# A change to a kernel

A Trainium2 kernel in raw Bass. Each change is traced through the code before it is run; then its result is given, and at the end why.

## The inputs

The reference program's inputs, by name, type and shape:

~~~text
x: float32 [32, 128, 128]
ctx_1024: float32 [32, 128, 128]
mask_Bx1xSxS2_if1: int32 [32, 1, 128, 128]
mask_BxS2_ik0: int32 [32, 128]
mask_BxS2xS_ik0: int32 [32, 128, 128]
L0_attn_WQ: float32 [128, 128]
L0_attn_WK: float32 [128, 128]
L0_attn_WV: float32 [128, 128]
L0_attn_WO: float32 [128, 128]
L0_xattn_w_q: float32 [128, 128]
L0_xattn_b_q: float32 [128]
L0_xattn_w_k: float32 [128, 128]
L0_xattn_b_k: float32 [128]
L0_xattn_w_v: float32 [128, 128]
L0_xattn_b_v: float32 [128]
L0_xattn_w_o: float32 [128, 128]
L0_xattn_b_o: float32 [128]
L0_ffn_Wg: float32 [128, 8]
L0_ffn_W1: float32 [8, 128, 256]
L0_ffn_W2: float32 [8, 256, 128]
L1_attn_slope_rate: float32 [8, 1, 1]
L1_attn_qkvu_w: float32 [512, 128]
L1_attn_qkvu_b: float32 [512]
L1_attn_out_w: float32 [128, 128]
L1_attn_out_b: float32 [128]
L1_attn_theta: float32 [8, 1, 16]
L1_ffn_expert_sel: float32 [64, 128]
L1_ffn_keys: float32 [64, 128, 128]
L1_ffn_values: float32 [64, 128, 128]
L2_attn_Wq: float32 [128, 128]
L2_attn_bq: float32 [128]
L2_attn_Wk: float32 [128, 128]
L2_attn_bk: float32 [128]
L2_attn_Wv: float32 [128, 128]
L2_attn_bv: float32 [128]
L2_attn_temperature: float32 [16, 1, 1]
L2_xattn_Wq: float32 [128, 128]
L2_xattn_bq: float32 [128]
L2_xattn_Wk: float32 [128, 128]
L2_xattn_bk: float32 [128]
L2_xattn_Wv: float32 [128, 128]
L2_xattn_bv: float32 [128]
L2_ffn_Wr: float32 [128, 8]
L2_ffn_Wi: float32 [8, 128, 128]
L2_ffn_Wo: float32 [8, 128, 128]
L3_attn_W_q: float32 [128, 128]
L3_attn_W_k: float32 [128, 128]
L3_attn_W_v: float32 [128, 128]
L3_attn_W_o: float32 [128, 128]
L3_attn_W_down_kv: float32 [128, 32]
L3_attn_W_up_k: float32 [32, 128]
L3_attn_W_up_v: float32 [32, 128]
L3_xattn_ln_w: float32 [128]
L3_xattn_ln_b: float32 [128]
L3_xattn_Wq: float32 [128, 512]
L3_xattn_Wkv: float32 [128, 1024]
L3_xattn_Wout: float32 [512, 128]
L3_ffn_w1: float32 [512, 128]
L3_ffn_b1: float32 [512]
L3_ffn_w2: float32 [128, 512]
L3_ffn_b2: float32 [128]
~~~

## The kernel

This version passes the check below. Parts that the changes do not touch are left out, as marked.

~~~python
import numpy as np
from contextlib import ExitStack
import concourse.bass as bass
import concourse.mybir as mybir
F32 = mybir.dt.float32
BF16 = mybir.dt.bfloat16
I32 = mybir.dt.int32
U32 = mybir.dt.uint32
ALU = mybir.AluOpType
ACT = mybir.ActivationFunctionType
AX = mybir.AxisListType.X
B, S, D = 32, 128, 128
G = 4
NG = B // G
GT = G * S
# ... lines 16 to 19 left out
ds = bass.ds
class Count:
    def __init__(self, sem):
        self.sem, self.base, self.per = sem, 0, 0
    def at(self, g, n):
        return self.sem, g * self.per + (self.base + n)
class Program:
# ... lines 27 to 33 left out
    def plan(self, **per):
        for name, n in per.items():
            self.count_of(name).per = n
        return [self.count_of(name) for name in per]
    def passed(self, passes):
        for s in self.counts.values():
            s.base += s.per * passes
            s.per = 0
def sb(p, ctx, name, shape, dt=F32):
    return ctx.enter_context(p.nc.sbuf_tensor(name, shape, dt))
class Chain:
    def __init__(self, eng, steps, g=0):
        self.eng, self.steps, self.g, self.n = eng, steps, g, 0
    def __call__(self, instruction):
        self.n += 1
        instruction.then_inc(self.steps.sem, 1)
        self.eng.wait_ge(*self.steps.at(self.g, self.n))
    def ends(self):
        assert self.n == self.steps.per, (self.steps.sem, self.n, self.steps.per)
def load_all(p):
    nc, ctx, ins = p.nc, p.ctx, p.inputs
    p.x = sb(p, ctx, "x_res", [128, B * D])
# ... lines 56 to 61 left out
    p.bank = [ctx.enter_context(nc.psum_tensor(f"bank{i}", [128, GT], F32)) for i in range(8)]
    p.w = {}
    def weight(name, shape, src=None):
        p.w[name] = sb(p, ctx, "w_" + name, shape)
        return p.w[name], ins[src or name]
# ... lines 67 to 74 left out
    rows = {"L0_xattn_b_v": 128, "L0_xattn_b_o": 128, "L1_attn_out_b": 128, "L2_attn_bk": 128,
            "L2_attn_bv": 128, "L2_xattn_bv": 128, "L3_ffn_b1": 512, "L3_ffn_b2": 128}
    for n, width in rows.items():
# ... lines 78 to 104 left out
    x_in, w_in, ones_m = (p.count_of(n) for n in ("x_in", "weights_in", "constant_steps"))
    with nc.Block(no_gpsimd_drain=True) as block:
        @block.sync
        def _(sp):
            for i in range(4):
                sp.dma_start(p.x[:, i * 1024:(i + 1) * 1024], ins["x"][:, i * 1024:(i + 1) * 1024]).then_inc(x_in.sem, 16)
            for t, src in loads:
                sp.dma_start(t[:], src).then_inc(w_in.sem, 16)
            sp.wait_ge(w_in.sem, 16 * len(loads))
        @block.gpsimd
        def _(pool):
# ... lines 116 to 120 left out
            for j in range(QUADS):
                rows = p.head_mask[32 * j:32 * j + 32, :]
                then(nc.gpsimd.affine_select(out=rows, in_=rows, compare_op=ALU.is_ge, fill=0.0, base=0,
                                             pattern=[[-HD, PER]], channel_multiplier=1))
                then(nc.gpsimd.affine_select(out=rows, in_=rows, compare_op=ALU.is_ge, fill=0.0, base=HD - 1,
                                             pattern=[[HD, PER]], channel_multiplier=-1))
        @block.vector
        def _(dve):
# ... lines 129 to 131 left out
            for b in range(B):
                nc.vector.bn_stats(p.stats[:, b, :], p.x[:, b * D:(b + 1) * D])
def norm_rows(p, name, again=None):
# ... lines 135 to 137 left out
    with ExitStack() as ctx:
        a, b, var, y, h, mean, root, veps = (
            sb(p, ctx, f"{name}_norm_{k}", [128, B]) for k in ("a", "b", "var", "y", "h", "mean", "root", "veps"))
        with nc.Block(no_gpsimd_drain=True) as block:
# ... lines 142 to 147 left out
            def _(dve):
# ... lines 149 to 162 left out
                then(v.tensor_scalar(b[:], b[:], 1.0 / D, None, ALU.mult))
# ... lines 164 to 178 left out
def rows_of_x(p, g, b, n=1):
    return p.x[:, ds(g * (G * D) + b * D, n * D)]
def normalise(p, dve, g, xn, xn_ready):
    for b in range(G):
        one = ds(g * G + b, 1)
        p.nc.vector.tensor_scalar(xn[:, b * D:(b + 1) * D], rows_of_x(p, g, b), p.rstd[:, one], p.shift[:, one],
                                  ALU.mult, ALU.add).then_inc(xn_ready.sem, 1)
def transpose_xn(p, pe, g, xn, xn_ready, bank, xnT_psum):
    for b in range(G):
        pe.wait_ge(*xn_ready.at(g, b + 1))
        last = p.nc.tensor.transpose(bank[:, b * S:(b + 1) * S], xn[:, b * D:(b + 1) * D], p.ident[:])
    last.then_inc(xnT_psum.sem, 1)
def row_statistics(p, dve, g, x_done):
    dve.wait_ge(*x_done.at(g, 1))
    for b in range(G):
        p.nc.vector.bn_stats(p.stats[:, ds(g * G + b, 1), :].rearrange("p a s -> p (a s)"), rows_of_x(p, g, b))
def batch(b):
    return slice(b * S, (b + 1) * S)
UNITS = 4 * G
def all_groups(eng, units):
    units(0, 0, UNITS, True, False)
    with eng.Fori(0, NG // 2 - 1) as i:
# ... lines 201 to 206 left out
def attention16(p, name, w_q, w_k, w_v, w_o=None, cross=False, b_q=None, b_k=None, b_v=None, b_o=None,
                scale=1.0, causal=False, where_mask=False, key_mask=False, decay=False):
    nc, ins = p.nc, p.inputs
    norm_rows(p, name)
    U = UNITS
    (xn_ready, xnT_psum, xnT_ready, q_psum, k_psum, v_psum, q_ready, k_ready, kmask_ready, v_ready, s_psum, max_ready,
     p_ready, t_psum, pt_ready, av_psum, r_ready, rT_psum, rT_ready, oT_ready, y_psum, x_done) = p.plan(
        xn_ready=G, xnT_psum=1, xnT_ready=1, q_psum=1, k_psum=1, v_psum=1, q_ready=1, k_ready=1, kmask_ready=U,
        v_ready=1, s_psum=U, max_ready=U, p_ready=U, t_psum=U, pt_ready=U, av_psum=G, r_ready=G,
        rT_psum=1, rT_ready=1, oT_ready=1, y_psum=1, x_done=1)
    ctx_in, mask_in, mask_ready, prep_ready = p.plan(ctx_in=16 * cross, mask_in=16 * (key_mask + 2 * where_mask),
                                                     mask_ready=(key_mask or 2 * where_mask), stage_prepared=0)
    raw_max, decayed, floor_steps, e_in, e_ready, z_psum, z_ready, ze_ready, sum_ready = p.plan(
# ... lines 220 to 222 left out
    r_steps, bias_added = p.plan(reciprocal_steps=G, bias_added=bool(b_o))
    w = p.w
    S_BANK, T_BANK, M_BANK, O_BANK = p.bank[0:4], p.bank[4:6], p.bank[6], p.bank[7]
    masked = causal or where_mask or key_mask
    with ExitStack() as ctx:
# ... lines 228 to 242 left out
        if where_mask:
# ... lines 244 to 246 left out
            z, ze = t("masked_v", [128, 2, GT]), t("masked_v_scaled", [128, G, D])
# ... lines 248 to 280 left out
        with nc.Block(no_gpsimd_drain=True) as block:
            if cross:
                @block.sync
                def _(sp):
                    def load(g):
                        sp.dma_start(ctxT[:], ins["ctx_T"][:, ds(g * GT, GT)]).then_inc(ctx_in.sem, 16)
                        if key_mask:
                            sp.dma_start(mask_q[:], ins["key_mask"].rearrange("(a b) k -> a b k", a=1)[:, ds(g * G, G), :]
                                         .to_broadcast([128, G, S])).then_inc(mask_in.sem, 16)
                        if where_mask:
                            sp.dma_start(mask_q[:].rearrange("p b k -> p (b k)"), ins["mask_qk"][:, ds(g * GT, GT)]).then_inc(mask_in.sem, 16)
                            sp.dma_start(mask_k[:], ins["mask_kq"][:, ds(g * GT, GT)]).then_inc(mask_in.sem, 16)
                    load(0)
                    with sp.Fori(1, NG) as g:
                        sp.wait_ge(*s_psum.at(g - 1, 1))
                        load(g)
# ... lines 297 to 324 left out
            def _(pe):
# ... lines 326 to 348 left out
                def values(g, a, b, first):
# ... lines 350 to 393 left out
                def outputs(g):
# ... lines 395 to 400 left out
                    last.then_inc(y_psum.sem, 1)
                def units(g, a, steps, first, last):
# ... lines 403 to 405 left out
                    for u in range(steps or AFTER):
# ... lines 407 to 412 left out
                        if u % 4 == 2 and not (first and u < 6) and not (not steps and u > 2):
                            h, ha, hu = before(g, a, u, 6)
                            values(h, ha, hu // 4, first)
# ... lines 416 to 468 left out
            def _(dve):
# ... lines 470 to 557 left out
                def add_output(g):
                    if b_o:
                        dve.wait_ge(*bias_added.at(g, 1))
                    dve.wait_ge(*y_psum.at(g, 1))
# ... lines 562 to 594 left out
class Router:
    def __init__(self, p, ctx, name, experts, kept, sigmoid=False, renormalise=False):
# ... lines 597 to 603 left out
        self.steps, self.logits_psum, self.logits_ready, self.scores_ready = p.plan(
# ... lines 605 to 618 left out
    def vector(self, dve, g, bank, gates, gates_ready):
# ... lines 620 to 651 left out
        for i in range(k):
            out = gates if i == 0 else self.part
            then(v.tensor_tensor(out[:], number, wide(self.where_f[:, :, i], n), ALU.is_equal))
            if i == 0:
                then(v.tensor_tensor(gates[:], gates[:], wide(self.top[:, :, 0], n), ALU.mult))
            else:
                then(v.tensor_tensor(self.part[:], self.part[:], wide(self.top[:, :, i], n), ALU.mult))
                last = v.tensor_tensor(gates[:], gates[:], self.part[:], ALU.add)
                if i < k - 1:
                    then(last)
        last.then_inc(gates_ready.sem, 1)
        then.ends()
def ffn_squared_relu(p, name):
    nc, ins, w = p.nc, p.inputs, p.w
    E, HALVES = 8, 2
    norm_rows(p, name)
    (xn_ready, xnT_psum, xnT_ready, h_psum, relu_ready, h_ready, y_psum, added, gates_ready, x_done) = p.plan(
        xn_ready=G, xnT_psum=1, xnT_ready=1, h_psum=E * HALVES, relu_ready=E * HALVES, h_ready=E * HALVES,
        y_psum=E, expert_added=E, gates_ready=1, x_done=1)
    w_in, prep = p.plan(expert_weights_in=0, stage_prepared=0)
    H_BANK, Y_BANK, L_BANK, M_BANK = p.bank[0:4], p.bank[4:6], p.bank[7], p.bank[6]
    with ExitStack() as ctx:
        t = lambda k, shape, dt=F32: sb(p, ctx, f"{name}_{k}", shape, dt)
        xn, xnT = front(p, name, ctx)
        w1, w2 = t("w1", [128, E, HALVES * 128]), t("w2", [128, E, HALVES, D])
        relu, h = t("relu", [128, 2, GT]), t("h", [128, 4, GT])
        gates = t("gates", [128, G, E])
        router = Router(p, ctx, name, E, 2, renormalise=True)
        with nc.Block(no_gpsimd_drain=True) as block:
            @block.sync
            def _(sp):
                sp.dma_start(w1[:], ins["L0_ffn_W1"]).then_inc(w_in.sem, 16)
                sp.dma_start(w2[:], ins["L0_ffn_W2"]).then_inc(w_in.sem, 16)
            @block.gpsimd
            def _(pool):
                Chain(pool, prep)(router.prepare(pool, prep))
                pool.wait_ge(*w_in.at(0, 32))
        prep.base += 1
        w_in.base += 32
        with nc.Block(no_gpsimd_drain=True) as block:
            @block.tensor
            def _(pe):
                mm = nc.tensor.matmul
                def up(g, e, a):
                    n = 2 * e + a
                    if n >= 4:
                        pe.wait_ge(*relu_ready.at(g, n - 3))
                    mm(H_BANK[n % 4][:], lhsT=w1[:, e, 128 * a:128 * a + 128], rhs=xnT[:], start=True, stop=True)\
                        .then_inc(h_psum.sem, 1)
                def down(g, e):
                    pe.wait_ge(*h_ready.at(g, 2 * e + 2))
                    if e >= 2:
                        pe.wait_ge(*added.at(g, e - 1))
                    for b in range(G):
                        for a in range(HALVES):
                            last = mm(Y_BANK[e % 2][:, batch(b)], lhsT=h[:, (2 * e + a) % 4, batch(b)], rhs=w2[:, e, a, :],
                                      start=(a == 0), stop=(a == 1))
                    last.then_inc(y_psum.sem, 1)
                with pe.Fori(0, NG) as g:
# ... lines 711 to 713 left out
                    for e in range(E):
                        up(g, e, 0)
                        up(g, e, 1)
                        if e:
                            down(g, e - 1)
                    down(g, E - 1)
            @block.scalar
            def _(act):
                nc.scalar.preload_act_table(ACT.Exp)
                with act.Fori(0, NG) as g:
# ... lines 724 to 726 left out
                    for n in range(E * HALVES):
                        act.wait_ge(*h_psum.at(g, n + 1))
                        if n >= 2:
                            act.wait_ge(*h_ready.at(g, n - 1))
                        nc.scalar.activation(relu[:, n % 2, :], H_BANK[n % 4][:], ACT.Relu).then_inc(relu_ready.sem, 1)
            @block.vector
            def _(dve):
                v = nc.vector
                def add_expert(g, e):
                    dve.wait_ge(*y_psum.at(g, e + 1))
                    if e:
                        dve.wait_ge(*added.at(g, e))
                    for b in range(G):
                        last = v.scalar_tensor_tensor(rows_of_x(p, g, b), Y_BANK[e % 2][:, batch(b)], gates[:, b, e:e + 1],
                                                      rows_of_x(p, g, b), ALU.mult, ALU.add)
                    last.then_inc(added.sem, 1)
                    if e == E - 1:
                        dve.wait_ge(*added.at(g, E))
                        v.tensor_copy(gates[:, 0, 0:1], gates[:, 0, 0:1]).then_inc(x_done.sem, 1)
                with dve.Fori(0, NG) as g:
                    normalise(p, dve, g, xn, xn_ready)
                    router.vector(dve, g, L_BANK, gates, gates_ready)
                    dve.wait_ge(*gates_ready.at(g, 1))
                    for n in range(E * HALVES):
                        dve.wait_ge(*relu_ready.at(g, n + 1))
                        if n >= 4:
                            dve.wait_ge(*y_psum.at(g, n // 2 - 1))
# ... lines 754 to 756 left out
                    add_expert(g, E - 1)
                    row_statistics(p, dve, g, x_done)
        p.passed(NG)
def ffn_linear_experts(p, name):
    nc, ins, w = p.nc, p.inputs, p.w
    E = 8
    norm_rows(p, name)
    xn_ready, xnT_psum, xnT_ready, y_psum, added, gates_ready, x_done = p.plan(
        xn_ready=G, xnT_psum=1, xnT_ready=1, y_psum=2 * G, expert_added=2 * G * 4, gates_ready=1, x_done=1)
    w_in, prep, product, copied = p.plan(expert_weights_in=0, stage_prepared=0, product_psum=0, product_ready=0)
    Y_BANK, L_BANK, M_BANK = p.bank[0:4], p.bank[7], p.bank[6]
    ORDER = [(0, 0), (1, 0), (0, 1), (1, 1), (2, 0), (3, 0), (2, 1), (3, 1)]
    with ExitStack() as ctx:
        t = lambda k, shape, dt=F32: sb(p, ctx, f"{name}_{k}", shape, dt)
        xn, xnT = front(p, name, ctx)
        wi, wo, wio = t("wiT", [128, E, 128]), t("wo", [128, E, D]), t("wio", [128, E, D])
        gates = t("gates", [128, G, E])
        router = Router(p, ctx, name, E, 2)
        with nc.Block(no_gpsimd_drain=True) as block:
            @block.sync
            def _(sp):
                sp.dma_start(wi[:], ins["L2_ffn_WiT"]).then_inc(w_in.sem, 16)
                sp.dma_start(wo[:], ins["L2_ffn_Wo"]).then_inc(w_in.sem, 16)
# ... lines 780 to 783 left out
            def _(pe):
                pe.wait_ge(*w_in.at(0, 32))
                for e in range(E):
# ... lines 787 to 794 left out
        w_in.base += 32
        product.base += 1
        with nc.Block(no_gpsimd_drain=True) as block:
            @block.tensor
            def _(pe):
                with pe.Fori(0, NG) as g:
# ... lines 801 to 803 left out
                    for n in range(2 * G):
                        b, i = ORDER[n]
                        if n >= 4:
                            pe.wait_ge(*added.at(g, 8 * ((n - 4) // 2) + 8))
                        nc.tensor.matmul(Y_BANK[(2 * b + i) % 4][:], lhsT=xnT[:, batch(b)],
                                         rhs=wio[:, 4 * i:4 * i + 4, :].rearrange("p e d -> p (e d)"),
                                         start=True, stop=True).then_inc(y_psum.sem, 1)
            @block.scalar
            def _(act):
                nc.scalar.preload_act_table(ACT.Exp)
                with act.Fori(0, NG) as g:
                    act.wait_ge(*xnT_psum.at(g, 1))
                    nc.scalar.activation(xnT[:], M_BANK[:], ACT.Copy).then_inc(xnT_ready.sem, 1)
                    router.scalar(act, g)
            @block.vector
            def _(dve):
                v = nc.vector
                with dve.Fori(0, NG) as g:
                    normalise(p, dve, g, xn, xn_ready)
                    router.vector(dve, g, L_BANK, gates, gates_ready)
                    dve.wait_ge(*gates_ready.at(g, 1))
                    n = 0
                    for n0 in (0, 4):
                        for i in range(2):
                            for e in range(4):
                                for b in (n0 // 2, n0 // 2 + 1):
                                    y = 2 * b + i
                                    if e == 0:
                                        dve.wait_ge(*y_psum.at(g, ORDER.index((b, i)) + 1))
                                    if n >= 2:
                                        dve.wait_ge(*added.at(g, n - 1))
                                    v.scalar_tensor_tensor(rows_of_x(p, g, b), Y_BANK[y % 4][:, batch(e)],
                                                           gates[:, b, 4 * i + e:4 * i + e + 1], rows_of_x(p, g, b),
                                                           ALU.mult, ALU.add).then_inc(added.sem, 1)
                                    n += 1
                    dve.wait_ge(*added.at(g, n))
                    v.tensor_copy(gates[:, 0, 0:1], gates[:, 0, 0:1]).then_inc(x_done.sem, 1)
                    row_statistics(p, dve, g, x_done)
        p.passed(NG)
def ffn_sigmoid_experts(p, name):
    nc, ins, w = p.nc, p.inputs, p.w
    E = 64
    norm_rows(p, name)
    xn_ready, xnT_psum, xnT_ready, gates_ready = p.plan(xn_ready=G, xnT_psum=1, xnT_ready=1, gates_ready=1)
    prep, = p.plan(stage_prepared=0)
    H_BANK, Y_BANK, L_BANK, M_BANK = p.bank[0:4], p.bank[4:8], p.bank[7], p.bank[6]
    with ExitStack() as ctx:
        t = lambda k, shape, dt=F32: sb(p, ctx, f"{name}_{k}", shape, dt)
        xn, xnT_now = front(p, name, ctx)
        gates_now = t("gates_now", [128, G, E])
        xnT, gates = t("xnT_all", [128, B * S]), t("gates", [128, B, E])
        keys, values = t("keys", [128, 2, 128]), t("values", [128, 2, D])
        relu = t("relu", [128, 4, GT])
        gate_now = t("gate_pair", [128, 2, B])
        router = Router(p, ctx, name, E, 4, sigmoid=True)
        with nc.Block(no_gpsimd_drain=True) as block:
            @block.gpsimd
            def _(pool):
                Chain(pool, prep)(router.prepare(pool, prep))
        prep.base += 1
        with nc.Block(no_gpsimd_drain=True) as block:
            @block.tensor
            def _(pe):
                with pe.Fori(0, NG) as g:
                    transpose_xn(p, pe, g, xn, xn_ready, M_BANK, xnT_psum)
                    pe.wait_ge(*xnT_ready.at(g, 1))
                    router.tensor(pe, g, xnT_now, w["L1_ffn_sel"], L_BANK)
            @block.scalar
            def _(act):
                nc.scalar.preload_act_table(ACT.Sigmoid)
                with act.Fori(0, NG) as g:
                    act.wait_ge(*xnT_psum.at(g, 1))
                    nc.scalar.activation(xnT_now[:], M_BANK[:], ACT.Copy).then_inc(xnT_ready.sem, 1)
                    nc.scalar.activation(xnT[:, ds(g * GT, GT)], M_BANK[:], ACT.Copy)
                    router.scalar(act, g)
            @block.vector
            def _(dve):
                with dve.Fori(0, NG) as g:
                    normalise(p, dve, g, xn, xn_ready)
                    router.vector(dve, g, L_BANK, gates_now, gates_ready)
                    dve.wait_ge(*gates_ready.at(g, 1))
                    nc.vector.tensor_copy(gates[:, ds(g * G, G), :], gates_now[:])
# ... lines 886 to 954 stand in the diff
    with p.nc.Block(no_gpsimd_drain=True) as block:
        @block.vector
        def _(dve):
            for b in range(B):
                p.nc.vector.bn_stats(p.stats[:, b, :], p.x[:, b * D:(b + 1) * D])
def linear_attention(p, name):
    nc, ins, w = p.nc, p.inputs, p.w
    C1 = 6.28125
    C2 = float(np.round((2 * np.pi - C1) * 2 ** 20) / 2 ** 20)
    C3 = 2 * np.pi - C1 - C2
    ROUND = 1.5 * 2 ** 23
    norm_rows(p, name)
    (xn_ready, xnT_psum, xnT_ready, qk_psum, v_psum, u_psum, act_ready, turned, v_ready, u_ready, s_psum, e_ready, o_psum,
     uo_ready, sq_ready, ms_psum, y_psum, ms_in, root_ready, bias_added, tail, x_done) = p.plan(
        xn_ready=G, xnT_psum=1, xnT_ready=1, qk_psum=4, v_psum=1, u_psum=1, silu_ready=4, turned_ready=4, v_ready=G,
        u_ready=1, s_psum=16, masked_ready=16, av_psum=G, gated_ready=1, squares_ready=1, mean_square_psum=1, y_psum=1,
        variance_ready=1, root_ready=1, bias_added=1, tail_steps=1, x_done=1)
    prep, angle, sines = p.plan(stage_prepared=0, angle_steps=0, table_ready=0)
    M_BANK, Y_BANK, O_BANK = p.bank[6], p.bank[5], p.bank[7]
    V_BANK, U_BANK = p.bank[4], p.bank[5]
    with ExitStack() as ctx:
        t = lambda k, shape, dt=F32: sb(p, ctx, f"{name}_{k}", shape, dt)
        xn, xnT = front(p, name, ctx)
        silu, qk = t("silu", [128, 2, GT]), t("qk", [128, 4, GT])
        uT, uo, sq = t("uT", [128, GT]), t("uo", [128, GT]), t("sq", [128, GT])
        vpad = t("vpad", [128, G, 8 * 32])
        energy = t("energy", [128, 2, 8, S])
        keep = t("keep", [128, 8, S])
        table, pos, th, turns, whole = (t(k, [128, 2, S]) for k in ("table", "pos", "th", "turns", "whole"))
        quarter = t("quarter", [128, 1])
        ones = t("ones", [128, 1])
        veps, root, rs = t("veps", [128, G]), t("root", [128, G]), t("rs", [128, G])
        with nc.Block(no_gpsimd_drain=True) as block:
            @block.gpsimd
            def _(pool):
                then = Chain(pool, prep)
                then(nc.gpsimd.iota(pos[:], pattern=[[0, 2], [1, S]], base=0, channel_multiplier=0,
                                    allow_small_or_imprecise_dtypes=True))
                then(nc.gpsimd.memset(quarter[:], 1.0))
                for j in range(4):
                    rows = quarter[32 * j:32 * j + 32, :]
                    then(nc.gpsimd.affine_select(out=rows, in_=rows, compare_op=ALU.is_ge, fill=0.0, base=15,
                                                 pattern=[[0, 1]], channel_multiplier=-1))
                then(nc.gpsimd.memset(keep[:], 1.0))
                then(nc.gpsimd.affine_select(out=keep[:], in_=keep[:], compare_op=ALU.is_ge, fill=0.0, base=0,
                                             pattern=[[0, 8], [1, S]], channel_multiplier=-1))
                then(nc.gpsimd.memset(vpad[:], 0.0))
                then(nc.gpsimd.memset(ones[:], 1.0))
            @block.vector
            def _(dve):
                v = nc.vector
                then = Chain(dve, angle)
                dve.wait_ge(*prep.at(0, 8))
                for i in range(2):
                    then(v.tensor_scalar(th[:, i, :], pos[:, i, :], w["L1_attn_theta"][:, i:i + 1], None, ALU.mult))
                then(v.tensor_scalar(quarter[:], quarter[:], 0.25, None, ALU.mult))
                then(v.tensor_scalar(turns[:], th[:], 1 / (2 * np.pi), quarter[:], ALU.mult, ALU.add))
                then(v.tensor_scalar(whole[:], turns[:], ROUND, ROUND, ALU.add, ALU.subtract))
                for c in (C1, C2, C3):
                    then(v.scalar_tensor_tensor(th[:], whole[:], -c, th[:], ALU.mult, ALU.add))
                then(v.tensor_scalar(quarter[:], quarter[:], 2 * np.pi, None, ALU.mult))
                then(v.tensor_scalar(th[:], th[:], quarter[:], 3.1415925, ALU.add, ALU.min))
                then(v.tensor_scalar(th[:], th[:], -3.1415925, None, ALU.max))
                for h in range(8):
                    at = keep[:, 2 * (h % 4) + h // 4, :]
                    then(v.tensor_scalar(at, at, w["L1_attn_slope"][:, h:h + 1], None, ALU.mult))
            @block.scalar
            def _(act):
                act.wait_ge(*angle.at(0, 19))
                nc.scalar.activation(table[:], th[:], ACT.Sin)
                nc.scalar.activation(keep[:], keep[:], ACT.Exp)
        prep.base += 10
        angle.base += 19
        with nc.Block(no_gpsimd_drain=True) as block:
            @block.tensor
            def _(pe):
                mm = nc.tensor.matmul
                def scores(g, b, r):
                    u = 4 * b + r
                    if b > 0:
                        pe.wait_ge(*e_ready.at(g, u - 3))
                    rows = slice(32 * r, 32 * r + 32)
                    for i in range(2):
                        last = mm(p.bank[r][:, batch(i)], lhsT=qk[rows, 2 + i, batch(b)], rhs=qk[rows, i, batch(b)],
                                  start=True, stop=True)
                    last.then_inc(s_psum.sem, 1)
                def values(g, b):
# ... lines 1042 to 1049 left out
                with pe.Fori(0, NG) as g:
# ... lines 1051 to 1060 left out
                    for u in range(16):
                        scores(g, u // 4, u % 4)
                        if u % 4 == 3 and u > 3:
                            values(g, u // 4 - 1)
                    values(g, 3)
# ... lines 1066 to 1070 left out
                    for b in range(G):
                        last = mm(Y_BANK[:, batch(b)], lhsT=uo[:, batch(b)], rhs=w["L1_attn_out_w"][:], start=True, stop=True)
                    last.then_inc(y_psum.sem, 1)
            @block.scalar
            def _(act):
                with act.Fori(0, NG) as g:
# ... lines 1077 to 1091 left out
            def _(dve):
                v = nc.vector
                with dve.Fori(0, NG) as g:
# ... lines 1095 to 1116 left out
                    v.tensor_scalar(veps[:], M_BANK[:, 0:G], 1.0 / D, 1e-6, ALU.mult, ALU.add).then_inc(ms_in.sem, 1)
# ... lines 1118 to 1124 left out
                    dve.wait_ge(*y_psum.at(g, 1))
                    for b in range(G):
                        last = v.scalar_tensor_tensor(rows_of_x(p, g, b), Y_BANK[:, batch(b)], rs[:, b:b + 1], rows_of_x(p, g, b),
# ... lines 1128 to 1131 left out
def single_head(p, name):
    nc, ins = p.nc, p.inputs
    norm_rows(p, name)
    (ctx_in, rows_in, xn_ready, xnT_psum, xnT_ready, s_psum, max_ready, p_ready, t_psum, pt_ready, y_psum, r_steps, x_done) = p.plan(
        ctx_in=16, ctx_rows_in=16, xn_ready=G, xnT_psum=1, xnT_ready=1, s_psum=1, max_ready=1, p_ready=1, t_psum=1,
        pt_ready=1, y_psum=1, reciprocal_steps=1, x_done=1)
    with ExitStack() as ctx:
        t = lambda k, shape, dt=F32: sb(p, ctx, f"{name}_{k}", shape, dt)
        xn, xnT = front(p, name, ctx)
        ctxT, rows, probs, probsT = (t(k, [128, GT]) for k in ("ctxT", "ctx_rows", "probs", "probsT"))
        nmax, rsum, rrec = t("nmax", [128, G]), t("rsum", [128, G]), t("rrec", [128, G])
        with nc.Block(no_gpsimd_drain=True) as block:
            @block.sync
            def _(sp):
                def load(g):
                    sp.dma_start(ctxT[:], ins["ctx_T"][:, ds(g * GT, GT)]).then_inc(ctx_in.sem, 16)
                    sp.dma_start(rows[:], ins["ctx_rows"][:, ds(g * GT, GT)]).then_inc(rows_in.sem, 16)
                load(0)
                with sp.Fori(1, NG) as g:
                    sp.wait_ge(*y_psum.at(g - 1, 1))
                    load(g)
            @block.tensor
            def _(pe):
                with pe.Fori(0, NG) as g:
# ... lines 1156 to 1167 left out
                    for b in range(G):
                        last = nc.tensor.matmul(p.bank[2][:, batch(b)], lhsT=probsT[:, batch(b)], rhs=rows[:, batch(b)], start=True, stop=True)
                    last.then_inc(y_psum.sem, 1)
            @block.scalar
            def _(act):
                nc.scalar.preload_act_table(ACT.Exp)
                with act.Fori(0, NG) as g:
# ... lines 1175 to 1182 left out
            def _(dve):
                v = nc.vector
                with dve.Fori(0, NG) as g:
# ... lines 1186 to 1194 left out
                    dve.wait_ge(*y_psum.at(g, 1))
# ... lines 1196 to 1201 left out
def channel_attention(p, name):
    nc, ins, w = p.nc, p.inputs, p.w
    norm_rows(p, name)
    (xn_ready, xnT_psum, xnT_ready, q_psum, k_psum, v_psum, q_ready, k_ready, v_ready, vmask_ready, s_psum, max_ready,
     p_ready, r_steps, qpad_ready, av_psum, x_done) = p.plan(
        xn_ready=G, xnT_psum=1, xnT_ready=1, q_psum=1, k_psum=1, v_psum=1, q_ready=1, k_ready=1, v_ready=1,
        kmask_ready=UNITS, s_psum=UNITS, max_ready=UNITS, p_ready=UNITS, reciprocal_steps=G, qpad_ready=G, av_psum=G, x_done=1)
    prep, = p.plan(stage_prepared=0)
    S_BANK, M_BANK, O_BANK = p.bank[0:4], p.bank[6], p.bank[7]
    with ExitStack() as ctx:
# ... lines 1212 to 1231 left out
        with nc.Block(no_gpsimd_drain=True) as block:
# ... lines 1233 to 1247 left out
            def _(pe):
# ... lines 1249 to 1257 left out
                def values(g, b, first):
# ... lines 1259 to 1284 left out
                def units(g, a, steps, first, last):
# ... lines 1286 to 1288 left out
                    for u in range(steps or AFTER):
                        if steps:
                            scores(g, a, u, first)
                        if u % 4 == 2 and not (first and u < 6):
                            h, ha, hu = before(g, a, u, 6)
                            values(h, hu // 4, first)
# ... lines 1295 to 1324 left out
            def _(dve):
# ... lines 1326 to 1337 left out
                def front(g, a, step):
                    if step == 0:
                        normalise(p, dve, g, xn, xn_ready)
                    for i, out, bias, psum, ready in ((1, vv, "L2_attn_bv", v_psum, v_ready), (2, k, "L2_attn_bk", k_psum, k_ready)):
                        if step == i:
                            dve.wait_ge(*psum.at(g, 1))
                            v.tensor_tensor(out[:, a, :].rearrange("p (b c) -> p b c", b=G), M_BANK[:].rearrange("p (b c) -> p b c", b=G),
                                            w[bias][:].unsqueeze(1).to_broadcast([128, G, D]), ALU.add).then_inc(ready.sem, 1)
# ... lines 1346 to 1370 left out
def latent_weights(p):
    nc, w = p.nc, p.w
    sum_ready, down_psum, down_ready, up_psum = p.plan(latent_sum_ready=0, latent_psum=0, latent_ready=0, latent_up_psum=0)
    with ExitStack() as ctx:
        both, down = sb(p, ctx, "latent_both", [128, 128]), sb(p, ctx, "latent_down", [32, 128])
        with nc.Block(no_gpsimd_drain=True) as block:
# ... lines 1377 to 1380 left out
            def _(pe):
# ... lines 1382 to 1385 left out
                for i, n in enumerate(("L3_attn_W_up_k", "L3_attn_W_up_v")):
                    last = nc.tensor.matmul(p.bank[1][:, batch(i)], lhsT=down[:], rhs=w[n][:], start=True, stop=True)
                last.then_inc(up_psum.sem, 1)
            @block.scalar
            def _(act):
                act.wait_ge(*down_psum.at(0, 1))
                nc.scalar.activation(down[:], p.bank[0][0:32, 0:128], ACT.Copy).then_inc(down_ready.sem, 1)
# ... lines 1393 to 1398 left out
def support_attention(p, name):
    nc, ins, w = p.nc, p.inputs, p.w
    HEADS, HD3, CH = 8, 64, 4
    norm_rows(p, name, again=1e-5)
    (ctx_in, mask_in, xn_ready, xnT_psum, xnT_ready, q_psum, q_ready, k_psum, k_ready, v_psum, v_ready, named, order_psum,
     bias_ready, floor_steps, s_psum, raw_max, max_ready, shift_ready, e_ready, p_ready, t_psum, pt_ready, av_psum,
     r_steps, sum_ready, o_ready, oT_psum, oT_ready, y_psum, x_part, x_done) = p.plan(
# ... lines 1406 to 1408 left out
        masked_sum_steps=G, o_ready=G, oT_psum=G, oT_ready=G, y_psum=G, expert_added=G, x_done=1)
    prep, = p.plan(stage_prepared=0)
    T_BANK, O_BANK, M_BANK = p.bank[4:6], p.bank[6], p.bank[7]
    with ExitStack() as ctx:
# ... lines 1413 to 1432 left out
        with nc.Block(no_gpsimd_drain=True) as block:
            @block.sync
            def _(sp):
                def load(g):
                    sp.dma_start(ctxT[:], ins["ctx_T"][:, ds(g * GT, GT)]).then_inc(ctx_in.sem, 16)
                    sp.dma_start(mask[:], ins["visible"][:, ds(g * GT, GT)]).then_inc(mask_in.sem, 16)
                load(0)
                with sp.Fori(1, NG) as g:
                    sp.wait_ge(*v_psum.at(g - 1, 4))
                    sp.wait_ge(*named.at(g - 1, 1))
                    load(g)
            @block.tensor
            def _(pe):
                mm = nc.tensor.matmul
                def scores(g, b):
# ... lines 1448 to 1453 left out
                    for ch in range(CH):
                        for r in range(2):
                            rows = slice(64 * r, 64 * r + 64)
                            last = mm(banks[r][:, batch(ch)], lhsT=qT[rows, ch, batch(b)], rhs=kT[rows, ch, batch(b)],
                                      start=False, stop=(ch == CH - 1), skip_group_check=True)
                    last.then_inc(s_psum.sem, 1)
                def output(g, b):
# ... lines 1461 to 1481 left out
                    for ch in range(CH):
                        last = mm(p.bank[2 * (b % 2)][:, 0:D], lhsT=oT[:, b % 2, batch(ch)], rhs=w["L3_xattn_Wout"][:, ch, :],
                                  start=(ch == 0), stop=(ch == CH - 1))
                    last.then_inc(y_psum.sem, 1)
                with pe.Fori(0, NG) as g:
# ... lines 1487 to 1514 left out
            def _(act):
                nc.scalar.preload_act_table(ACT.Exp)
                with act.Fori(0, NG) as g:
# ... lines 1518 to 1549 left out
            def _(dve):
# ... lines 1551 to 1561 left out
                def output(g, b):
# ... lines 1563 to 1576 left out
                    dve.wait_ge(*y_psum.at(g, b + 1))
                    v.tensor_tensor(rows_of_x(p, g, b), rows_of_x(p, g, b), p.bank[2 * (b % 2)][:, 0:D], ALU.add).then_inc(x_part.sem, 1)
                with dve.Fori(0, NG) as g:
# ... lines 1580 to 1608 left out
def quantised_ffn(p, name):
    nc, ins, w = p.nc, p.inputs, p.w
# ... lines 1611 to 1613 left out
    (xn_ready, q_steps, qT_psum, qT_ready, h_psum, h_in, h_ready, sums_ready, am_ready, ms_in, root_ready, tail, q2_steps,
     t_psum, t_ready, y_psum, x_done, added_steps) = p.plan(
        xn_ready=G, quantise_steps=5 + G + 1, xnT_psum=1, xnT_ready=1, h_psum=G, relu_ready=G, h_ready=G, squares_ready=G,
        max_ready=G, variance_ready=1, root_ready=1, tail_steps=5, quantise_2_steps=2 * G, t_psum=G, pt_ready=G, y_psum=1,
        x_done=1, added_steps=G)
    w_in, prep, prep_sum, prep_psum, prep_steps = p.plan(expert_weights_in=0, stage_prepared=0, weight_sums_ready=0, product_psum=0, angle_steps=0)
    M_BANK, T_BANK, Y_BANK = p.bank[6], p.bank[4:6], p.bank[7]
    with ExitStack() as ctx:
        t = lambda k, shape, dt=F32: sb(p, ctx, f"{name}_{k}", shape, dt)
        xn = t("xn", [128, GT])
        w1, w2, q1, q2 = t("w1", [128, F]), t("w2", [128, CH * D]), t("q1", [128, F], BF16), t("q2", [128, CH * D], BF16)
# ... lines 1625 to 1630 left out
        with nc.Block(no_gpsimd_drain=True) as block:
            @block.sync
            def _(sp):
                sp.dma_start(w1[:], ins["L3_ffn_w1T"]).then_inc(w_in.sem, 16)
                sp.dma_start(w2[:], ins["L3_ffn_w2T"]).then_inc(w_in.sem, 16)
# ... lines 1636 to 1644 left out
            def _(dve):
                v = nc.vector
                then = Chain(dve, prep_steps)
                dve.wait_ge(*w_in.at(0, 32))
# ... lines 1649 to 1651 left out
                then(v.tensor_scalar(mean[:], M_BANK[:, 0:2], 1.0 / (F * D), 1e-5, ALU.mult, ALU.max))
# ... lines 1653 to 1658 left out
        for s, n in ((w_in, 32), (prep, 1), (prep_sum, 2), (prep_psum, 1), (prep_steps, 9)):
            s.base += n
        with nc.Block(no_gpsimd_drain=True) as block:
            @block.tensor
            def _(pe):
                mm = nc.tensor.matmul
                with pe.Fori(0, NG) as g:
# ... lines 1666 to 1670 left out
                    for b in range(G):
                        mm(p.bank[b][:], lhsT=xqT[:, batch(b)], rhs=q1[:], start=True, stop=True).then_inc(h_psum.sem, 1)
                    def second(b):
                        pe.wait_ge(*t_ready.at(g, b + 1))
                        for ch in range(CH):
                            last = mm(Y_BANK[:, batch(b)], lhsT=hqT[:, b % 2, batch(ch)], rhs=q2[:, batch(ch)],
# ... lines 1677 to 1687 left out
                    second(G - 1).then_inc(y_psum.sem, 1)
            @block.scalar
            def _(act):
                with act.Fori(0, NG) as g:
# ... lines 1692 to 1704 left out
            def _(dve):
                v = nc.vector
                with dve.Fori(0, NG) as g:
# ... lines 1708 to 1721 left out
                    for b in range(G):
                        dve.wait_ge(*h_psum.at(g, b + 1))
# ... lines 1724 to 1746 left out
                    dve.wait_ge(*y_psum.at(g, 1))
                    for b in range(G):
                        v.scalar_tensor_tensor(xn[:, batch(b)], Y_BANK[:, batch(b)], back2[:, b:b + 1], w["L3_ffn_b2"][:], ALU.mult, ALU.add)\
# ... lines 1750 to 1754 left out
def store_out(p, out):
    nc, stored = p.nc, p.count_of("out_stored")
    with nc.Block(no_gpsimd_drain=True) as block:
        @block.sync
        def _(sp):
            for i in range(4):
                sp.dma_start(out[:, i * 1024:(i + 1) * 1024], p.x[:, i * 1024:(i + 1) * 1024]).then_inc(stored.sem, 16)
            sp.wait_ge(stored.sem, 64)
# ... lines 1763 to 1769 left out
STAGES = [
# ... lines 1771 to 1782 left out
    lambda p: (latent_weights(p), attention16(p, "L3a", "L3_attn_W_q", "L3_K", "L3_V", "L3_attn_W_o", scale=D ** -0.5, decay=True)),
# ... lines 1784 to 1786 left out
def layouts(i):
    a = {k: np.asarray(v) for k, v in i.items()}
    T = lambda m: np.ascontiguousarray(m.T)
    rows = lambda m: np.ascontiguousarray(m.transpose(1, 0, 2)).reshape(128, -1)
    cols = lambda m: np.ascontiguousarray(m.transpose(2, 0, 1)).reshape(128, -1)
    o = {"x": rows(a["x"]), "ctx_T": cols(a["ctx_1024"]), "ctx_rows": rows(a["ctx_1024"])}
    m = a["mask_Bx1xSxS2_if1"][:, 0]
    o["mask_qk"], o["mask_kq"] = rows(m), cols(m)
    o["key_mask"] = a["mask_BxS2_ik0"]
    o["visible"] = rows(a["mask_BxS2xS_ik0"])
# ... lines 1797 to 1809 left out
    o["L1_ffn_keys"] = cols(a["L1_ffn_keys"].transpose(0, 2, 1))
    o["L1_ffn_values"] = rows(a["L1_ffn_values"])
    o["L3_ffn_w1T"] = T(a["L3_ffn_w1"])
    o["L3_ffn_w2T"] = rows(np.ascontiguousarray(a["L3_ffn_w2"].T).reshape(4, 128, 128))
# ... lines 1814 to 1829 left out
def kernel(**inputs):
# ... lines 1831 to 1835 left out
    out = nc.dram_tensor("out", (128, B * D), F32, kind="ExternalOutput").ap()
    build(nc, aps, out)
    got = run_bass_kernel_spmd(nc, [arrays], core_ids=[0]).results[0]["out"]
    return np.ascontiguousarray(got.reshape(128, B, D).transpose(1, 0, 2))
~~~

## The check

Each version is built for the chip and then run in the instruction-level simulator with its race detector on. The run must end, and the outputs must be finite and agree with the reference within bounds. A version can fail by a data race, a semaphore race, a deadlock, NaN or inf, wrong values, a read of memory that it has not written, or a refusal by the build. The simulator fills memory that was never written with NaN and refuses most reads of bytes that still belong to an earlier tile.

## Change 1, to the kernel above

~~~diff
--- before.py
+++ after.py
@@ -886,69 +886,77 @@
         p.passed(NG)
         w_in, h_psum, relu_ready, y_psum, added, gate_ready = p.plan(
             expert_weights_in=64, h_psum=2 * NG, relu_ready=2 * NG, y_psum=2 * NG, expert_added=2 * NG, gates_ready=2)
+        def passes(eng, run):
+            run(0, True)
+            with eng.Fori(1, E // 2) as i:
+                run(i, False)
         with nc.Block(no_gpsimd_drain=True) as block:
             @block.sync
             def _(sp):
-                def load(i):
+                def run(i, first):
                     for a in range(2):
+                        if not first:
+                            sp.wait_ge(*y_psum.at(i - 1, NG * (a + 1)))
                         sp.dma_start(keys[:, a, :], ins["L1_ffn_keys"][:, ds((2 * i + a) * 128, 128)]).then_inc(w_in.sem, 16)
                         sp.dma_start(values[:, a, :], ins["L1_ffn_values"][:, ds((2 * i + a) * D, D)]).then_inc(w_in.sem, 16)
-                load(0)
-                with sp.Fori(1, E // 2) as i:
-                    sp.wait_ge(*y_psum.at(i - 1, 2 * NG))
-                    load(i)
+                passes(sp, run)
             @block.tensor
             def _(pe):
                 mm = nc.tensor.matmul
-                def up(i, n):
-                    if n >= 4:
+                def up(i, n, first):
+                    if n % NG == 0:
+                        pe.wait_ge(*w_in.at(i, 32 * (n // NG) + 32))
+                    if not (first and n < 4):
                         pe.wait_ge(*relu_ready.at(i, n - 3))
                     mm(H_BANK[n % 4][:], lhsT=keys[:, n // NG, :], rhs=xnT[:, (n % NG) * GT:(n % NG + 1) * GT],
                        start=True, stop=True).then_inc(h_psum.sem, 1)
-                def down(i, n):
+                def down(i, n, first):
                     pe.wait_ge(*relu_ready.at(i, n + 1))
-                    if n >= 4:
+                    if not (first and n < 4):
                         pe.wait_ge(*added.at(i, n - 3))
                     for b in range(G):
                         last = mm(Y_BANK[n % 4][:, batch(b)], lhsT=relu[:, n % 4, batch(b)], rhs=values[:, n // NG, :],
                                   start=True, stop=True)
                     last.then_inc(y_psum.sem, 1)
-                with pe.Fori(0, E // 2) as i:
-                    pe.wait_ge(*w_in.at(i, 64))
+                def run(i, first):
                     for n in range(2 * NG):
-                        up(i, n)
+                        up(i, n, first)
                         if n >= 2:
-                            down(i, n - 2)
-                    down(i, 2 * NG - 2)
-                    down(i, 2 * NG - 1)
-                    pe.wait_ge(*added.at(i, 2 * NG))
+                            down(i, n - 2, first)
+                    down(i, 2 * NG - 2, first)
+                    down(i, 2 * NG - 1, first)
+                passes(pe, run)
             @block.scalar
             def _(act):
-                with act.Fori(0, E // 2) as i:
+                def run(i, first):
                     for n in range(2 * NG):
                         act.wait_ge(*h_psum.at(i, n + 1))
-                        if n >= 4:
+                        if not (first and n < 4):
                             act.wait_ge(*y_psum.at(i, n - 3))
                         nc.scalar.activation(relu[:, n % 4, :], H_BANK[n % 4][:], ACT.Relu).then_inc(relu_ready.sem, 1)
+                passes(act, run)
             @block.vector
             def _(dve):
                 v = nc.vector
-                with dve.Fori(0, E // 2) as i:
-                    for a in range(2):
-                        v.tensor_copy(gate_now[:, a, :], gates[:, :, ds(2 * i + a, 1)].rearrange("p b a -> p (b a)"))\
-                            .then_inc(gate_ready.sem, 1)
-                    dve.wait_ge(*gate_ready.at(i, 2))
+                def run(i, first):
                     for n in range(2 * NG):
+                        a = n // NG
+                        if n % NG == 0:
+                            if not first:
+                                dve.wait_ge(*added.at(i - 1, NG * (a + 1)))
+                            v.tensor_copy(gate_now[:, a, :], gates[:, :, ds(2 * i + a, 1)].rearrange("p b a -> p (b a)"))\
+                                .then_inc(gate_ready.sem, 1)
+                            dve.wait_ge(*gate_ready.at(i, a + 1))
                         dve.wait_ge(*y_psum.at(i, n + 1))
-                        if n >= NG:
+                        if not (first and n < NG):
                             dve.wait_ge(*added.at(i, n - NG + 1))
                         for b in range(G):
                             k = (n % NG) * G + b
                             rows = p.x[:, k * D:(k + 1) * D]
-                            last = v.scalar_tensor_tensor(rows, Y_BANK[n % 4][:, batch(b)], gate_now[:, n // NG, k:k + 1],
+                            last = v.scalar_tensor_tensor(rows, Y_BANK[n % 4][:, batch(b)], gate_now[:, a, k:k + 1],
                                                           rows, ALU.mult, ALU.add)
                         last.then_inc(added.sem, 1)
-                    dve.wait_ge(*added.at(i, 2 * NG))
+                passes(dve, run)
         p.passed(E // 2)
         all_statistics(p)
 def all_statistics(p):
~~~

### Trace

Step 1. Hunks, in order.
- New `passes(eng, run)`: `run(0, True)`, then `Fori(1, E // 2)` with `run(i, False)`; E = 64, so passes 0 and 1..31.
- Sync: the single wait on `y_psum` for 2 * NG becomes a wait per half, NG * (a + 1), before the loads of `keys[:, a]` and `values[:, a]`; `w_in`.
- Tensor: `pe.wait_ge(*w_in.at(i, 64))` becomes 32 at n = 0 and 64 at n = 8; `up` and `down` wait across passes on `relu_ready` and `added`; the closing `added` wait goes. H banks 0..3, Y banks 4..7.
- Scalar: the `y_psum` wait crosses passes; `relu`.
- Vector: each half copies its own `gate_now`; `added` waits cross passes; the closing wait goes.

Step 2. Sync and the reuse of keys and values. NG = B // G = 8, and `y_psum` advances 16 per pass. In pass 1, a = 0 waits for `y_psum.at(0, 8)` = base + 8, that is, down(7) of pass 0. Slot 0 is read by up 0..7 and down 0..7. In PE order up(7) precedes down(7), and the skill page on TensorE states that matmuls complete in program order. So every reader of slot 0 is finished. For a = 1 the wait is base + 16, down(15), which covers up 8..15. Pass 31 gives 16*30 + 8 and 16*30 + 16, both reached. Overwriting is safe on both halves.

Step 3. What does the new PE wait on `w_in` prove? In pass 0 the sync queue runs, with `if not first:` skipping every wait:
- keys[:,0], +16
- values[:,0], +16
- keys[:,1], +16
- values[:,1], +16

All four are in flight at once on one semaphore. PE runs `pe.wait_ge(*w_in.at(i, 32 * (n // NG) + 32))`, at n = 0 base + 32. The four together can add 64. Can 32 be reached without the first two being complete? The Trainium skill's DMA page says a DMA's 16 increments come from engines that finish independently (and unused engines' shares are posted at once), that completion is not in order per issuing engine, and that two DMAs in flight sharing one semaphore let a later one's increments fill an earlier one's count. For example, keys0 gives 16, values0 gives 8, keys1 gives 8: the sum is 32 while half of values0 has not landed. Or keys0 itself is at 12 with the rest made up by values0 and keys1. Then `mm(H_BANK[0][:], lhsT=keys[:, 0, :], ...)` reads `keys` with no order to its write. The old threshold of 64 equalled everything issued, because the next load waited for the pass to end; it had one meaning only.

Step 4. Does some other line restore the order? On sync there is nothing between the a = 0 and a = 1 loads in pass 0. On PE, the only wait before up(0) on the weights is the 32. `values[:, 0, :]` in down(0) is guarded by `relu_ready` and `added`, neither of which carries DMA completion. Nothing closes the question for pass 0.

Step 5. Middle trip, pass i = 5. The a = 0 loads go out at y_psum base + 72, the a = 1 loads at base + 80. PE reaches up(5, 0) after down(4, 15), waiting for w_in base + 320 + 32 = 352. The a = 0 loads were issued eight downs earlier, but nothing waits for their completion before the a = 1 loads are issued: sync waits on `y_psum` alone. Both pairs may be in flight again, so 352 is ambiguous again. At n = 8 the wait is 384, the total issued so far, since the pass 6 loads for a = 0 need y_psum of pass 5 at 8, and down(7) comes after up(9) in PE order. That is past the wait, so the second wait is unambiguous; only the first of each pass is not.

Step 6. H banks. up(i, n) writes bank n % 4 and waits relu_ready n - 3. Pass 1, n = 0: 16 - 3 = 13, the ACT read of n = 12 from pass 0, same bank as 12 % 4 = 0. n = 3: 16, n = 15 in bank 3. Pass 0 skips for n < 4, first use in the block. No conflict.

Step 7. `relu`. ACT n = 0 in pass 1 waits y_psum 13, down(12), the last reader of slot 0. Down waits relu_ready n + 1. Sound in both directions.

Step 8. Y banks. down(i, n) waits added n - 3: pass 1, n = 0 is 13, DVE's add of n = 12 on bank 4. n = 1 is 14. PE writes and DVE reads of one bank are separated by `y_psum` and `added`.

Step 9. Vector. In pass 1, n = 0 waits added.at(0, 8) = 8, the last reader of gate_now slot 0; at n = 8 it waits added.at(0, 16) = 16, covering slot 1's readers. `gate_ready` is 2 per pass: base + 2i + 1, then + 2, matching the two increments. The rows of x: n = 0 in pass 1 waits added 16 - 7 = 9, which is n = 8 of pass 0, the previous write of rows 0..3. n = 7 waits 16, n = 15. In pass 0, n = 8 waits 1. Same-engine read-after-write is therefore covered by semaphore, as the DVE page demands.

Step 10. Liveness. up(i, 0) needs the a = 0 load, which needs down(i-1, 7), earlier in PE order. up(i, 8) needs down(i-1, 15), also earlier. down(i, 0) needs added 13 of the previous pass, and DVE needs y_psum 13, already issued. No cycle. Counts per pass are 64, 16, 16, 16, 16, 2, equal to the plan.

Step 11. The removed `dve.wait_ge(*added.at(i, 2 * NG))` at the end. After the last pass, `all_statistics` reads p.x in a new block. `load_all` likewise ends with unsignalled `bn_stats`, whose consumers stand in a later block, but the block exit's code is not printed. This stays a smaller doubt and would in any case come after step 3.

Step 12. Weighing. The bank, slot and gate rotations all close, and no deadlock appears. The fault is the wait at `w_in` base + 64i + 32, which increments from four DMAs can meet in pass 0 before any other weight-dependent work. It holds on the first trip as a matter of structure, whatever the timing. The unordered read of `keys[:, 0]` is its consequence, so a data race is the second candidate. The forecast is that the race detector would report a semaphore wait that different increments can meet.

Verdict before the run: it fails with a semaphore race (chance of passing: 8 in 100).

### Result

The version failed with a semaphore race.

~~~text
SemaphoreRace: PE (I-8157) waits for semaphore $148 expert_weights_in >= 64, which can be met by SP (I-8117) (incremented it to 48), SP (I-8118) (incremented it to 64) and also by SP (I-8119) (incremented it to 80), SP (I-8120) (incremented it to 96): on hardware the wait may pass after either.
~~~

## Trying a fix

Step 3 found it. In pass 0, `expert_weights_in` starts at 32: I-8117 and I-8118 are the a = 0 loads, reaching 64; I-8119 and I-8120 are the a = 1 loads, reaching 80 and 96. Each half needs its own semaphore; `ctx_rows_in` is idle here.

~~~diff
--- before.py
+++ after.py
@@ -885,6 +885,6 @@
                     nc.vector.tensor_copy(gates[:, ds(g * G, G), :], gates_now[:])
         p.passed(NG)
-        w_in, h_psum, relu_ready, y_psum, added, gate_ready = p.plan(
-            expert_weights_in=64, h_psum=2 * NG, relu_ready=2 * NG, y_psum=2 * NG, expert_added=2 * NG, gates_ready=2)
+        *w_in, h_psum, relu_ready, y_psum, added, gate_ready = p.plan(
+            expert_weights_in=32, ctx_rows_in=32, h_psum=2 * NG, relu_ready=2 * NG, y_psum=2 * NG, expert_added=2 * NG, gates_ready=2)
         def passes(eng, run):
             run(0, True)
@@ -898,6 +898,6 @@
                         if not first:
                             sp.wait_ge(*y_psum.at(i - 1, NG * (a + 1)))
-                        sp.dma_start(keys[:, a, :], ins["L1_ffn_keys"][:, ds((2 * i + a) * 128, 128)]).then_inc(w_in.sem, 16)
-                        sp.dma_start(values[:, a, :], ins["L1_ffn_values"][:, ds((2 * i + a) * D, D)]).then_inc(w_in.sem, 16)
+                        sp.dma_start(keys[:, a, :], ins["L1_ffn_keys"][:, ds((2 * i + a) * 128, 128)]).then_inc(w_in[a].sem, 16)
+                        sp.dma_start(values[:, a, :], ins["L1_ffn_values"][:, ds((2 * i + a) * D, D)]).then_inc(w_in[a].sem, 16)
                 passes(sp, run)
             @block.tensor
@@ -906,5 +906,5 @@
                 def up(i, n, first):
                     if n % NG == 0:
-                        pe.wait_ge(*w_in.at(i, 32 * (n // NG) + 32))
+                        pe.wait_ge(*w_in[n // NG].at(i, 32))
                     if not (first and n < 4):
                         pe.wait_ge(*relu_ready.at(i, n - 3))
~~~

Each wait now counts exactly the 32 of its own half. The next pass's loads into that half follow a `y_psum` count whose matmul comes after that wait. `single_head`, whose waits are left out, runs before this stage and ends with its own `p.passed`, so the waits here, which use `at`, should start from the right base of `ctx_rows_in`. The main risks are that unseen use and a hidden fault at the block's end, where `gates` in the preceding block offers a passing precedent. Chance of passing: 88 in 100.

The patched version passed the check.

The run confirms the per-slot counts: the race is gone and no hidden fault followed; the patched version was not run on a chip. The patch cures the fault and keeps the per-half loads, the waits across passes and their overlap. It gives up only a dedicated semaphore: `ctx_rows_in` is shared with `single_head`, whose waits are left out.

## Why change 1 failed

The rule is in the message and in the Trainium skill's DMA page: engines finish independently, and two DMAs in flight that share a semaphore can fill each other's count. Before the change, PE waited for all 64 of a pass, and the next load waited for `y_psum` at 2 * NG. A chip could read stale weights: the page reports stale reads from such sharing in one test program on trn2. That was not run for this kernel.

The trace in hindsight. The trace's forecast was right, and step 3 decided it, with its base + 32 and its four loads in flight. Step 4 gives `added` as a guard of down(0), but `if not (first and n < 4)` skips that wait in pass 0; its conclusion stands. Step 5's middle trip recounts correctly (352, then 384); the message shows only the first pass. The doubt in step 11 about the removed closing `added` wait rests on unprinted block-exit code; the patched version also lacks that wait and passed, which settles it for the checker only. Steps 6 to 10 close the bank, `relu`, `gate_now`, x-row and liveness questions, and the patched version keeps those lines.

To carry over. When a wait for a whole batch of DMAs is split into partial counts, check whether a later DMA on the same semaphore can be in flight at the smaller threshold. If it can, each group needs its own semaphore, or the later loads must be held until the wait has passed or until every increment that it counts has arrived.
